# A change to a kernel

A Trainium2 kernel in Tile. Each change is traced through the code before it is run; then its result is given, and at the end why.

## The kernel

This version passes the check below.

~~~python
from contextlib import ExitStack
import concourse.bass as bass
import concourse.tile as tile
from concourse import mybir
from concourse.masks import make_identity
from concourse._compat import with_exitstack
F32 = mybir.dt.float32
BF = mybir.dt.bfloat16
I32 = mybir.dt.int32
AF = mybir.ActivationFunctionType
ALU = mybir.AluOpType
AX = mybir.AxisListType
PSUM = bass.MemoryType.PSUM
DRAM = bass.MemoryType.DRAM
EPS = 1e-5
def split_edges(n_edges):
    for p in range(128, 0, -1):
        if n_edges % p == 0:
            return p, n_edges // p
@with_exitstack
def general_path(
    ctx: ExitStack,
    tc: tile.TileContext,
    x: bass.AP,
    src: bass.AP,
    dst: bass.AP,
    edge_attr: bass.AP,
    edge_type: bass.AP,
    weights: bass.AP,
    roots: bass.AP,
    biases: bass.AP,
    edge_w: bass.AP,
    edge_b: bass.AP,
    out: bass.AP,
):
    nc = tc.nc
    P = 128
    N, D = x.shape
    E, A = edge_attr.shape
    L, R = weights.shape[:2]
    NT = (N + P - 1) // P
    NP = NT * P
    K = R * NP
    HI = K // P
    NLAST = N - (NT - 1) * P
    EP, ET = split_edges(E)
    S = P - 1
    T = 4 * ((E // S + 1 + 3) // 4)
    ROWS = T * S + 1
    A1 = A + 1
    W = A + 3
    PAD = float(K + 1)
    DC = D // P
    NB = (R + 1) * DC
    const = ctx.enter_context(tc.tile_pool(name="const", bufs=1))
    dram = ctx.enter_context(tc.tile_pool(name="dram", bufs=1, space=DRAM))
    table = dram.tile([ROWS, W], F32, name="table")
    attr_t = dram.tile([A1, T * P], F32, name="attr_t")
    sums = dram.tile([K, D], F32, name="sums")
    x_mid = [dram.tile([N, D], F32, name=f"x_mid{l}") for l in range(L - 1)]
    def unordered(ins, group, reason):
        tc.declare_no_dep(ins.ins, group=group, reason=reason)
        tc.add_to_no_dep_group(group, ins.ins)
    def after_all(ins, earlier):
        for e in earlier:
            tc.add_manual_dep(ins.ins, e.ins.name, mybir.DependencyInfo(
                mybir.DependencyClass.Sync, mybir.DependencyReason.DATA))
    ident = const.tile([P, P], F32, name="ident")
    make_identity(nc, ident)
    ident_b = const.tile([P, P], BF, name="ident_b")
    nc.vector.tensor_copy(ident_b, ident)
    iota_f = const.tile([P, P], F32, name="iota_f")
    nc.gpsimd.iota(iota_f, pattern=[[1, P]], base=0, channel_multiplier=0,
                   allow_small_or_imprecise_dtypes=True)
    rel = const.tile([P, P], F32, name="rel")
    nc.gpsimd.iota(rel, pattern=[[1, P]], base=0, channel_multiplier=-1,
                   allow_small_or_imprecise_dtypes=True)
    row_f = const.tile([P, 1], F32, name="row_f")
    nc.gpsimd.iota(row_f, pattern=[[1, 1]], base=0, channel_multiplier=1,
                   allow_small_or_imprecise_dtypes=True)
    before = const.tile([P, P], F32, name="before")
    nc.vector.tensor_scalar(before, rel, 0.0, None, op0=ALU.is_gt)
    after = const.tile([P, P], F32, name="after")
    nc.vector.tensor_scalar(after, rel, 0.0, None, op0=ALU.is_lt)
    shift = const.tile([P, P], F32, name="shift")
    nc.vector.tensor_scalar(shift, rel, 1.0, None, op0=ALU.is_equal)
    ones = const.tile([P, P], F32, name="ones")
    nc.vector.memset(ones, 1.0)
    b_sb = const.tile([1, L, D], F32, name="b_sb")
    nc.scalar.dma_start(b_sb, biases[None, :, :])
    ew_sb = const.tile([A1, D], F32, name="ew_sb")
    nc.scalar.dma_start(ew_sb[:A, :], edge_w)
    nc.scalar.dma_start(ew_sb[A:A1, :], edge_b[None, :])
    x0 = const.tile([P, NT, D], F32, name="x0")
    nc.vector.memset(x0[:, NT - 1, :], 0.0)
    if NT > 1:
        nc.scalar.dma_start(x0[:, :NT - 1, :],
                            x[:(NT - 1) * P, :].rearrange("(c p) d -> p c d", p=P))
    nc.scalar.dma_start(x0[:NLAST, NT - 1, :], x[(NT - 1) * P:, :])
    inv = const.tile([P, HI], F32, name="inv")
    src_i = const.tile([P, T], I32, name="src_i")
    seg = const.tile([P, T], F32, name="seg")
    row_i = const.tile([P, T], I32, name="row_i")
    GA = 8
    with tc.tile_pool(name="keys", bufs=1) as keys, tc.tile_pool(name="hot", bufs=3) as hot, \
            tc.tile_pool(name="hist", bufs=1, space=PSUM) as hist_p:
        zero = keys.tile([P, 2048], F32, name="zero")
        nc.gpsimd.memset(zero, 0.0)
        zeroed = []
        flat = sums.rearrange("(p a) d -> p (a d)", p=P)
        width = K * D // P
        for c0 in range(0, width, 2048):
            c1 = min(width, c0 + 2048)
            zeroed.append(nc.sync.dma_start(flat[:, c0:c1], zero[:, :c1 - c0]))
        pad = keys.tile([P, W], F32, name="pad")
        nc.vector.memset(pad, 0.0)
        nc.vector.memset(pad[:, A1:A1 + 1], PAD)
        nc.sync.dma_start(table[0:1, :], pad[:1, :])
        for r0 in range(E + 1, ROWS, P):
            r1 = min(ROWS, r0 + P)
            nc.sync.dma_start(table[r0:r1, :], pad[:r1 - r0, :])
        dst_i = keys.tile([EP, ET], I32, name="dst_i")
        nc.sync.dma_start(dst_i, dst.rearrange("(p t) -> p t", p=EP))
        typ_i = keys.tile([EP, ET], I32, name="typ_i")
        nc.sync.dma_start(typ_i, edge_type.rearrange("(p t) -> p t", p=EP))
        src_e = keys.tile([EP, ET], I32, name="src_e")
        nc.sync.dma_start(src_e, src.rearrange("(p t) -> p t", p=EP))
        lo_i = keys.tile([EP, ET], I32, name="lo_i")
        nc.vector.tensor_scalar(lo_i, dst_i, P - 1, None, op0=ALU.bitwise_and)
        hi_i = keys.tile([EP, ET], I32, name="hi_i")
        nc.vector.tensor_scalar(hi_i, dst_i, 7, None, op0=ALU.arith_shift_right)
        lo = keys.tile([EP, ET], BF, name="lo")
        nc.vector.tensor_copy(lo, lo_i)
        hi = keys.tile([EP, ET], BF, name="hi")
        nc.vector.scalar_tensor_tensor(hi, typ_i, float(NT), hi_i, op0=ALU.mult, op1=ALU.add)
        meta = keys.tile([EP, ET, 3], F32, name="meta")
        nc.vector.memset(meta[:, :, 0], 1.0)
        key = keys.tile([EP, ET], F32, name="key")
        nc.vector.scalar_tensor_tensor(key, typ_i, float(NP), dst_i, op0=ALU.mult, op1=ALU.add)
        nc.vector.tensor_scalar(meta[:, :, 1], key, 1.0, None, op0=ALU.add)
        nc.vector.tensor_copy(meta[:, :, 2], src_e)
        iota_b = keys.tile([P, HI if HI > P else P], BF, name="iota_b")
        nc.gpsimd.iota(iota_b, pattern=[[1, iota_b.shape[1]]], base=0, channel_multiplier=0,
                       allow_small_or_imprecise_dtypes=True)
        before_b = keys.tile([P, P], BF, name="before_b")
        nc.vector.tensor_copy(before_b, before)
        def one_hots(t0, g):
            oh_lo = hot.tile([EP, GA, P], BF, name="oh_lo")
            nc.vector.tensor_tensor(oh_lo[:, :g], iota_b[:EP, None, :P].to_broadcast([EP, g, P]),
                                    lo[:, t0:t0 + g, None].to_broadcast([EP, g, P]), op=ALU.is_equal)
            oh_hi = hot.tile([EP, GA, HI], BF, name="oh_hi")
            nc.vector.tensor_tensor(oh_hi[:, :g], iota_b[:EP, None, :HI].to_broadcast([EP, g, HI]),
                                    hi[:, t0:t0 + g, None].to_broadcast([EP, g, HI]), op=ALU.is_equal)
            return oh_lo, oh_hi
        count_p = hist_p.tile([P, HI], F32, name="count_p")
        for t0 in range(0, ET, GA):
            g = min(GA, ET - t0)
            oh_lo, oh_hi = one_hots(t0, g)
            for i in range(g):
                nc.tensor.matmul(count_p, oh_lo[:, i, :], oh_hi[:, i, :],
                                 start=(t0 + i == 0), stop=(t0 + i == ET - 1))
        count = keys.tile([P, HI], F32, name="count")
        nc.vector.tensor_copy(count, count_p)
        least1 = keys.tile([P, HI], F32, name="least1")
        nc.vector.tensor_scalar(least1, count, 1.0, None, op0=ALU.max)
        nc.vector.reciprocal(inv, least1)
        run_a = keys.tile([P, HI], F32, name="run_a")
        run_b = keys.tile([P, HI], F32, name="run_b")
        nc.vector.memset(run_a[:, 0:1], 0.0)
        nc.vector.tensor_copy(run_a[:, 1:], count[:, :HI - 1])
        cur, nxt, step = run_a, run_b, 1
        while step < HI:
            nc.vector.tensor_copy(nxt[:, :step], cur[:, :step])
            nc.vector.tensor_add(nxt[:, step:], cur[:, step:], cur[:, :HI - step])
            cur, nxt, step = nxt, cur, 2 * step
        first_p = hist_p.tile([P, HI], F32, name="first_p")
        nc.tensor.matmul(first_p, before, count, start=True, stop=False)
        nc.tensor.matmul(first_p, ones, cur, start=False, stop=True)
        first = keys.tile([P, HI], F32, name="first")
        nc.vector.tensor_copy(first, first_p)
        used_p = hist_p.tile([P, HI], F32, name="used_p")
        nc.tensor.matmul(used_p, ident, first, start=True, stop=False, skip_group_check=True)
        place = keys.tile([EP, ET], F32, name="place")
        puts = []
        place_i = keys.tile([EP, ET], I32, name="place_i")
        with tc.tile_pool(name="rank", bufs=3) as rank, \
                tc.tile_pool(name="rank_p", bufs=2, space=PSUM) as rank_p:
            for t0 in range(0, ET, GA):
                g = min(GA, ET - t0)
                rec = rank.tile([EP, GA, W], F32, name="rec", bufs=4)
                nc.sync.dma_start(rec[:, :g, :A],
                                  edge_attr.rearrange("(p t) a -> p t a", p=EP)[:, t0:t0 + g, :])
                nc.scalar.activation(rec[:, :g, A:], meta[:, t0:t0 + g, :], AF.Copy)
                oh_lo, oh_hi = one_hots(t0, g)
                for h0 in range(0, g, 4):
                    h = min(4, g - h0)
                    row_p = rank_p.tile([P, 4, P], F32, name="row_p")
                    for i in range(h):
                        c = t0 + h0 + i
                        nc.tensor.matmul(row_p[:, i, :EP], lo[:, c:c + 1].to_broadcast([EP, P]),
                                         ident_b[:EP, :EP], start=True, stop=True)
                    lo_t = rank.tile([P, 4, P], F32, name="lo_t")
                    nc.vector.tensor_scalar(lo_t[:, :h, :EP], row_p[:, :h, :EP], row_f, None,
                                            op0=ALU.is_equal)
                    same = rank.tile([EP, 4, P], BF, name="same")
                    nc.vector.tensor_tensor(
                        same[:, :h, :EP], row_p[:EP, :h, :EP],
                        lo[:, t0 + h0:t0 + h0 + h, None].to_broadcast([EP, h, EP]), op=ALU.is_equal)
                    nc.vector.tensor_mul(same[:, :h, :EP], same[:, :h, :EP],
                                         before_b[:EP, None, :EP].to_broadcast([EP, h, EP]))
                    for i0 in range(0, h, 2):
                        n = min(2, h - i0)
                        at_p = rank_p.tile([EP, 2, HI], F32, name="at_p")
                        for i in range(i0, i0 + n):
                            used = rank.tile([P, HI], F32, name="used", bufs=4)
                            nc.scalar.activation(used, used_p, AF.Copy)
                            j = h0 + i
                            nc.tensor.matmul(used_p, oh_lo[:, j, :], oh_hi[:, j, :], start=False,
                                             stop=(t0 + j == ET - 1), skip_group_check=True)
                            nc.tensor.matmul(at_p[:, i - i0, :], lo_t[:, i, :EP], used,
                                             start=True, stop=False)
                            nc.tensor.matmul(at_p[:, i - i0, :], same[:, i, :EP], oh_hi[:, j, :],
                                             start=False, stop=True)
                        mine = rank.tile([EP, 2, HI], F32, name="mine")
                        j = h0 + i0
                        nc.vector.tensor_mul(mine[:, :n], at_p[:, :n], oh_hi[:, j:j + n, :])
                        nc.vector.tensor_reduce(place[:, t0 + j:t0 + j + n], mine[:, :n], AX.X, ALU.add)
                nc.vector.tensor_scalar(place_i[:, t0:t0 + g], place[:, t0:t0 + g], 1.0, None, op0=ALU.add)
                for i in range(g):
                    put = nc.gpsimd.indirect_dma_start(
                        out=table[:, :],
                        out_offset=bass.IndirectOffsetOnAxis(ap=place_i[:, t0 + i:t0 + i + 1], axis=0),
                        in_=rec[:, i, :], in_offset=None)
                    unordered(put, "table", "each edge has a row of its own")
                    puts.append(put)
    with tc.tile_pool(name="prep1", bufs=1) as prep1, tc.tile_pool(name="prep", bufs=3) as prep, \
            tc.tile_pool(name="prep_p", bufs=2, space=PSUM) as prep_p:
        key1 = prep1.tile([P, T], F32, name="key1")
        for t0 in range(0, T, GA):
            g = min(GA, T - t0)
            rec = prep.tile([P, GA, W], F32, name="rec_s")
            got = nc.sync.dma_start(rec[:, :g, :], bass.AP(
                tensor=table.tensor, offset=table.offset + t0 * S * W, ap=[[W, P], [S * W, g], [1, W]]))
            after_all(got, puts)
            nc.vector.tensor_copy(key1[:, t0:t0 + g], rec[:, :g, A1])
            nc.vector.tensor_copy(src_i[:, t0:t0 + g], rec[:, :g, A1 + 1])
            turned = prep.tile([A1, GA, P], F32, name="turned")
            for h0 in range(0, g, 4):
                h = min(4, g - h0)
                turn_p = prep_p.tile([A1, 4, P], F32, name="turn_p")
                for i in range(h):
                    nc.tensor.transpose(turn_p[:, i, :], rec[:, h0 + i, :A1], ident)
                nc.scalar.activation(turned[:, h0:h0 + h, :], turn_p[:, :h, :], AF.Copy)
            nc.scalar.dma_start(attr_t[:, t0 * P:(t0 + g) * P],
                                turned[:, :g, :].rearrange("a g p -> a (g p)"))
        begins = prep1.tile([P, T, 2], F32, name="begins")
        for c0 in range(0, T, 512):
            c1 = min(T, c0 + 512)
            prev_p = prep_p.tile([P, 512], F32, name="prev_p")
            nc.tensor.matmul(prev_p[:, :c1 - c0], shift, key1[:, c0:c1], start=True, stop=True)
            nc.vector.tensor_tensor(begins[:, c0:c1, 0], key1[:, c0:c1], prev_p[:, :c1 - c0],
                                    op=ALU.not_equal)
            seg_p = prep_p.tile([P, 512], F32, name="prev_p")
            nc.tensor.matmul(seg_p[:, :c1 - c0], after, begins[:, c0:c1, 0], start=True, stop=True)
            nc.vector.tensor_copy(seg[:, c0:c1], seg_p[:, :c1 - c0])
        nc.vector.tensor_mul(begins[:, :, 1], begins[:, :, 0], key1)
        nowhere = prep1.tile([P, 1], F32, name="nowhere")
        nc.vector.tensor_scalar(nowhere, row_f, PAD, None, op0=ALU.add)
        minus = prep1.tile([P, 1], F32, name="minus")
        nc.vector.tensor_scalar(minus, nowhere, 1.0, -1.0, op0=ALU.add, op1=ALU.mult)
        done = prep1.tile([P, 1], F32, name="done")
        nc.vector.tensor_scalar(done, row_f, 0.0, None, op0=ALU.is_gt)
        for c0 in range(0, T, 200):
            c1 = min(T, c0 + 200)
            to_p = prep_p.tile([P, 200, 2], F32, name="to_p")
            for t0 in range(c0, c1, 4):
                h = min(4, c1 - t0)
                oh = prep.tile([P, 4, P], F32, name="oh_seg")
                nc.vector.tensor_tensor(oh[:, :h], iota_f[:, None, :].to_broadcast([P, h, P]),
                                        seg[:, t0:t0 + h, None].to_broadcast([P, h, P]), op=ALU.is_equal)
                for i in range(h):
                    nc.tensor.matmul(to_p[:, t0 + i - c0, :], oh[:, i, :], begins[:, t0 + i, :],
                                     start=True, stop=True)
            to = prep.tile([P, 200, 2], F32, name="to")
            nc.vector.tensor_copy(to[:, :c1 - c0], to_p[:, :c1 - c0])
            row_s = prep.tile([P, 200], F32, name="row_s")
            nc.vector.scalar_tensor_tensor(row_s[:, :c1 - c0], to[:, :c1 - c0, 0], minus,
                                           to[:, :c1 - c0, 1], op0=ALU.mult, op1=ALU.add)
            nc.vector.tensor_scalar(row_i[:, c0:c1], row_s[:, :c1 - c0], done, nowhere,
                                    op0=ALU.mult, op1=ALU.add)
    state = ctx.enter_context(tc.tile_pool(name="state", bufs=1))
    x_sb = state.tile([P, NT, D], F32, name="x_sb")
    edge = ctx.enter_context(tc.tile_pool(name="edge", bufs=3))
    wpool = ctx.enter_context(tc.tile_pool(name="wpool", bufs=1))
    node = ctx.enter_context(tc.tile_pool(name="node", bufs=1))
    eps = const.tile([P, 1], F32, name="eps")
    nc.vector.memset(eps, EPS)
    def edge_phase(l, x_rows, readers):
        with tc.tile_pool(name=f"edge_p{l}", bufs=3, space=PSUM) as edge_p:
            last, puts = None, []
            for t0 in range(0, T, 2):
                if t0 % GA == 0:
                    g = min(GA, T - t0)
                    at = edge.tile([A1, GA, P], F32, name="at", bufs=2)
                    nc.sync.dma_start(at[:, :g, :].rearrange("a g p -> a (g p)"),
                                      attr_t[:, t0 * P:(t0 + g) * P])
                xs = edge.tile([P, 2, D], F32, name="xs", bufs=2)
                ew_p = edge_p.tile([P, 2, D], F32, name="ew_p")
                for i in range(2):
                    t = t0 + i
                    nc.gpsimd.indirect_dma_start(
                        out=xs[:, i, :], out_offset=None, in_=x_rows[:, :],
                        in_offset=bass.IndirectOffsetOnAxis(ap=src_i[:, t:t + 1], axis=0))
                    nc.tensor.matmul(ew_p[:, i, :], at[:, t % GA, :], ew_sb, start=True, stop=True)
                oh = edge.tile([P, 2, P], F32, name="oh")
                nc.vector.tensor_tensor(oh, iota_f[:, None, :].to_broadcast([P, 2, P]),
                                        seg[:, t0:t0 + 2, None].to_broadcast([P, 2, P]), op=ALU.is_equal)
                prod = edge.tile([P, 2, D], F32, name="prod", bufs=2)
                nc.vector.tensor_mul(prod, ew_p, xs)
                msg = edge.tile([P, 2, D], F32, name="msg", bufs=2)
                nc.scalar.activation(msg, prod, AF.Relu)
                sum_p = edge_p.tile([P, 2, D], F32, name="sum_p")
                for i in range(2):
                    if last is None:
                        nc.vector.memset(msg[0:1, 0, :], 0.0)
                    else:
                        nc.vector.tensor_copy(msg[0:1, i, :], last)
                    nc.tensor.matmul(sum_p[:, i, :], oh[:, i, :], msg[:, i, :], start=True, stop=True)
                    last = sum_p[0:1, i, :]
                res = edge.tile([P, 2, D], F32, name="res", bufs=2)
                nc.scalar.activation(res, sum_p, AF.Copy)
                for i in range(2):
                    put = nc.gpsimd.indirect_dma_start(
                        out=sums[:, :],
                        out_offset=bass.IndirectOffsetOnAxis(ap=row_i[:, t0 + i:t0 + i + 1], axis=0),
                        in_=res[:, i, :], in_offset=None, bounds_check=K - 1, oob_is_err=False)
                    unordered(put, f"sums{l}", "each segment has a row of its own")
                    after_all(put, readers)
                    puts.append(put)
        return puts
    def load_weights(l):
        w_sb = wpool.tile([P, NB, D], F32, name="w_sb")
        nc.scalar.dma_start(w_sb[:, :R * DC, :], weights[l].rearrange("r (c p) e -> p (r c) e", p=P))
        nc.scalar.dma_start(w_sb[:, R * DC:, :], roots[l].rearrange("(c p) e -> p c e", p=P))
        return w_sb
    def node_phase(l, w_sb, x_in, x_out, puts):
        loads = []
        rows = sums.rearrange("(r c p) d -> c p r d", r=R, p=P)
        with tc.tile_pool(name=f"node_p{l}", bufs=2, space=PSUM) as node_p:
            for c in range(NT):
                n = P if c < NT - 1 else NLAST
                h = node.tile([P, R, D], F32, name="h", bufs=2)
                loads.append(nc.sync.dma_start(h, rows[c]))
                after_all(loads[-1], puts)
                hs = node.tile([P, R, D], F32, name="hs")
                nc.vector.tensor_mul(hs, h, inv[:, c::NT, None].to_broadcast([P, R, D]))
                t_p = node_p.tile([P, NB, P], F32, name="t_p")
                for k in range(NB):
                    r, d = divmod(k, DC)
                    block = hs[:, r, d * P:(d + 1) * P] if r < R else x_in[:, c, d * P:(d + 1) * P]
                    nc.tensor.transpose(t_p[:, k, :], block, ident)
                t_s = node.tile([P, NB, P], F32, name="t_s")
                nc.scalar.activation(t_s[:, :NB // 2], t_p[:, :NB // 2], AF.Copy)
                nc.vector.tensor_copy(t_s[:, NB // 2:], t_p[:, NB // 2:])
                o_p = node_p.tile([P, D], F32, name="o_p")
                for k in range(NB):
                    nc.tensor.matmul(o_p, t_s[:, k, :], w_sb[:, k, :], start=(k == 0), stop=False)
                nc.tensor.matmul(o_p, ones[0:1, :], b_sb[:, l, :], start=False, stop=True)
                nc.vector.scalar_tensor_tensor(x_sb[:, c, :], o_p, 0.0, x_in[:, c, :],
                                               op0=ALU.max, op1=ALU.add)
                if x_out is not None:
                    nc.scalar.dma_start(x_out[c * P:c * P + n, :], x_sb[:n, c, :])
                    continue
                y = node.tile([P, D], F32, name="y")
                nc.vector.tensor_add(y, x_sb[:, c, :], x0[:, c, :])
                stats = node.tile([P, nc.vector.BN_STATS_DIM], F32, name="stats")
                nc.vector.bn_stats(stats, y)
                mv = node.tile([P, nc.vector.BN_AGGR_DIM], F32, name="mv")
                nc.vector.bn_aggr(mv, stats)
                std = node.tile([P, 1], F32, name="std")
                nc.scalar.activation(std, mv[:, 1:2], AF.Sqrt, bias=eps)
                rstd = node.tile([P, 1], F32, name="rstd")
                nc.vector.reciprocal(rstd, std)
                o_s = node.tile([P, D], F32, name="o_s", bufs=2)
                nc.vector.tensor_scalar(o_s, y, mv[:, 0:1], rstd, op0=ALU.subtract, op1=ALU.mult)
                nc.sync.dma_start(out[c * P:c * P + n, :], o_s[:n, :])
        return loads
    readers = zeroed
    for l in range(L):
        w_sb = load_weights(l)
        puts = edge_phase(l, x if l == 0 else x_mid[l - 1], readers)
        readers = node_phase(l, w_sb, x0 if l == 0 else x_sb, x_mid[l] if l < L - 1 else None, puts)
@with_exitstack
def ordered_path(ctx, tc, x, edge_attr, weights, roots, biases, edge_w, edge_b, out, src_i, seg, place_i, consts, rows,
                 first_rows):
    nc = tc.nc
    P = 128
    N, D = x.shape
    E, A = edge_attr.shape
    L, R = weights.shape[:2]
    NT = (N + P - 1) // P
    T = (E + P - 1) // P
    T -= T % -2
    U = T // 2
    A1 = A + 1
    DC = D // P
    UP = P // 2
    WK = R * WIN
    AHEAD = 9
    order, _, moved, least, most = schedule(N, E, 1)
    reach = []
    for u, (lo, hi) in enumerate(zip(least, most)):
        if u < order[0]:
            reach.append((ASIDE + lo, ASIDE + hi))
        elif lo // RING == hi // RING:
            reach.append((lo % RING, hi % RING))
        else:
            reach.append((0, RING - 1))
    ident, ones, iota_w = consts
    dram = ctx.enter_context(tc.tile_pool(name="dram_o", bufs=1, space=DRAM))
    at_all = dram.tile([(U + GROUP - 1) // GROUP, P, GROUP * P], F32, name="at_all")
    x_mid = [dram.tile([N, D], F32, name=f"x_mid{l}") for l in range(L - 1)]
    big = ctx.enter_context(tc.tile_pool(name="big", bufs=1))
    ew_sb = big.tile([P, D], F32, name="ew_sb")
    for row in (0, UP):
        nc.scalar.dma_start(ew_sb[row:row + A, :], edge_w)
        nc.scalar.dma_start(ew_sb[row + A:row + A1, :], edge_b[None, :])
    x_all = big.tile([P, NT, D], F32, name="x_all")
    x_root = big.tile([P, ROOTS, D], F32, name="x_root")
    acc = big.tile([P, DC + 1, R, ASIDE + 2 * P + WIN], F32, name="acc")
    inv = big.tile([P, NT, R], F32, name="inv")
    zero = big.tile([P, 1], F32, name="zero_o")
    nc.vector.memset(zero, 0.0)
    eps = big.tile([P, 1], F32, name="eps")
    nc.vector.memset(eps, EPS)
    full_ones = big.tile([P, P], BF, name="full_ones")
    nc.vector.memset(full_ones, 1.0)
    ans = [big.tile([P, 4, 2, UP], F32, name=f"an{i}") for i in range(3)]
    for an in ans:
        nc.vector.memset(an, 0.0)
        nc.vector.memset(an[:, :, :, A:A1], 1.0)
    for c in range(DC + 1):
        if c < DC // 2:
            nc.vector.memset(acc[:, c], 0.0)
        else:
            nc.scalar.activation(acc[:, c].rearrange("p r n -> p (r n)"),
                                 zero.to_broadcast([P, R * (ASIDE + 2 * P + WIN)]), AF.Copy)
    nc.vector.memset(x_all[:, NT - 1, :], 0.0)
    edge = ctx.enter_context(tc.tile_pool(name="edge", bufs=2))
    wpool = ctx.enter_context(tc.tile_pool(name="wpool", bufs=1))
    o_pool = ctx.enter_context(tc.tile_pool(name="o_p", bufs=1, space=PSUM))
    r_pool = ctx.enter_context(tc.tile_pool(name="r_p", bufs=1, space=PSUM))
    groups = list(dict.fromkeys(u // 4 for u in order))
    at_groups = list(dict.fromkeys(u // GROUP for u in order))
    def first_of(p, n):
        return p == 0 or order[p - 1] // n != order[p] // n
    def last_of(p, n):
        return p == U - 1 or order[p + 1] // n != order[p] // n
    def load_attrs(g):
        an = ans[groups.index(g) % 3]
        t0 = 8 * g
        full = min(8, E // P - t0)
        if full > 0:
            nc.sync.dma_start(an.rearrange("p k i a -> p (k i) a")[:, :full, :A],
                              edge_attr[t0 * P:(t0 + full) * P, :].rearrange("(g p) a -> p g a", p=P))
        if 0 <= full < 8 and (t0 + full) * P < E:
            nc.sync.dma_start(an.rearrange("p k i a -> p (k i) a")[:E - (t0 + full) * P, full, :A],
                              edge_attr[(t0 + full) * P:, :])
    def load_x(c0):
        n = min(6, NT - 1 - c0)
        if n > 0:
            nc.scalar.dma_start(x_all[:, c0:c0 + n, :], x[c0 * P:(c0 + n) * P, :].rearrange("(c p) d -> p c d", p=P))
        if c0 + 6 >= NT - 1:
            last = N - (NT - 1) * P
            nc.scalar.dma_start(x_all[:last, NT - 1, :], x[N - last:, :])
    def load_root(l):
        r_sb = wpool.tile([P, DC, D], F32, name="r_sb")
        nc.sync.dma_start(r_sb, roots[l].rearrange("(c p) e -> p c e", p=P))
        b_sb = wpool.tile([P, D], F32, name="b_sb")
        nc.sync.dma_start(b_sb, biases[l:l + 1, :].to_broadcast([P, D]))
        return r_sb, b_sb
    def pairs_in(g):
        return min(GROUP, U - GROUP * g)
    def load_at(l, g):
        at = edge.tile([P, GROUP, P], F32, name="at", bufs=3)
        if l > 0:
            nc.sync.dma_start(at[:, :pairs_in(g)].rearrange("p k e -> p (k e)"), at_all[g, :, :pairs_in(g) * P])
        return at
    def layer(l, r_sb, b_sb, ats, pools):
        h_pool = pools.enter_context(tc.tile_pool(name="h_p", bufs=2 if l == 0 else 3, space=PSUM))
        ew_pool = pools.enter_context(tc.tile_pool(name="ew_p", bufs=3, space=PSUM))
        if l == 0:
            t_pool = pools.enter_context(tc.tile_pool(name="turn_p", bufs=1, space=PSUM))
        LAG = 1 if l == 0 else 2
        starts = schedule(N, E, LAG)[1]
        moved = schedule(N, E, LAG)[2]
        x_rows = x if l == 0 else x_mid[l - 1]
        w_sb = wpool.tile([P, R * DC, D], F32, name="w_sb")
        CH = DC + 1 if l == 0 else DC
        xs, ew_ps, ohs, h_ps, turns, o_ps, rs = {}, {}, {}, {}, {}, {}, {}
        x0s, mvs, oh_bs, t_ss, places = {}, {}, {}, {}, []
        r_next, ats_next = (None, None), {}
        def gather(u):
            p = order.index(u)
            if l == 0 and p < FIRST:
                xs[u // 2] = first_rows[u // 2]
            else:
                if first_of(p, 2):
                    xs[u // 2] = room(rows, D)
                gather_pair(nc, xs[u // 2], x_rows, src_i, u)
        def store_at(g):
            nc.sync.dma_start(at_all[g, :, :pairs_in(g) * P], ats[g][:, :pairs_in(g)].rearrange("p k e -> p (k e)"))
        def pairs_of(q):
            return range(min(2, U - 2 * q))
        def turn(q):
            turns[q] = t_pool.tile([P, 2, P], F32, name="turn_p")
            for k in pairs_of(q):
                nc.tensor.transpose(turns[q][:, k, :], ans[groups.index(q // 2) % 3][:, q % 2 * 2 + k].rearrange("p i a -> p (i a)"),
                                    ident)
        def keep_attrs(q):
            n = len(pairs_of(q))
            g = 2 * q // GROUP
            if g not in ats:
                ats[g] = load_at(0, g)
            nc.scalar.activation(ats[g][:, 2 * q % GROUP:2 * q % GROUP + n], turns[q][:, :n, :], AF.Copy)
        def make_ew(q):
            ew_ps[q] = {i: ew_pool.tile([P, 2, D], F32, name="ew_p") for i in (1, 0)}
            for k in pairs_of(q):
                for i in range(2):
                    nc.tensor.matmul(ew_ps[q][i][:, k, :],
                                     ats[2 * q // GROUP][i * UP:i * UP + A1, (2 * q + k) % GROUP, :],
                                     ew_sb[i * UP:i * UP + A1, :], start=True, stop=True)
        def weigh(q):
            n = len(pairs_of(q))
            for i in (1, 0):
                there = xs[q][:, :n, i, :]
                nc.vector.tensor_mul(there, ew_ps[q][i][:, :n, :], there)
        def bound(q):
            there = xs[q][:, :len(pairs_of(q))]
            nc.scalar.activation(there, there, AF.Relu)
        def one_hot(q):
            ohs[q] = edge.tile([P, 4, WK], F32, name="oh", bufs=3)
            n = 2 * len(pairs_of(q))
            for t in range(n):
                nc.vector.tensor_scalar(ohs[q][:, t, :], iota_w, seg[:, 4 * q + t:4 * q + t + 1], None,
                                        op0=ALU.is_equal)
            if l == 0:
                oh_bs[q] = edge.tile([P, 4, WK], BF, name="oh_b", bufs=3)
                nc.scalar.activation(oh_bs[q][:, :n], ohs[q][:, :n], AF.Copy)
        def reduce(u):
            h_ps[u] = h_pool.tile([P, DC + 1, WK], F32, name="h_p")
            for d in range(CH):
                for i in range(2):
                    nc.tensor.matmul(h_ps[u][:, d, :],
                                     xs[u // 2][:, u % 2, i, d * P:(d + 1) * P] if d < DC else full_ones,
                                     (ohs if d < DC else oh_bs)[u // 2][:, u % 2 * 2 + i, :],
                                     start=(i == 0), stop=(i == 1))
        def add(u):
            if places[:1] != [u // 8]:
                u0 = u // 8 * 8
                k = min(4, -(-(U - u0) // 2))
                _, packed = nc.values_load_multi_w_load_instructions(
                    place_i[0:1, u0 // 2:u0 // 2 + k], engines=[mybir.EngineType.DVE], min_val=0, max_val=PACK * PACK - 1,
                    skip_runtime_bounds_check_because="each half is a place in acc")
                places[:] = [u // 8]
                for v in packed:
                    places.extend([v & (PACK - 1), v >> PACK.bit_length() - 1])
            place = nc.s_assert_within(places[1 + u % 8], *reach[u],
                                       skip_runtime_bounds_check_because="it is a place in acc")
            there = acc[:, :CH, :, bass.ds(place, WIN)]
            nc.vector.tensor_tensor(there, h_ps[u][:, :CH].rearrange("p c (r w) -> p c r w", r=R), there, op=ALU.add)
        def root_turn(c):
            rs[c] = r_pool.tile([P, 2, DC * P], F32, name="r_p")
            for d in range(DC):
                nc.tensor.transpose(rs[c][:, 0, d * P:(d + 1) * P], x_all[:, c, d * P:(d + 1) * P], ident)
        def root_turned(c):
            t_ss[c] = edge.tile([P, DC, P], F32, name="t_s", bufs=1)
            nc.scalar.activation(t_ss[c], rs[c][:, 0, :], AF.Copy)
        def root_mul(c):
            for d in range(DC):
                nc.tensor.matmul(rs[c][:, 1, :], t_ss[c][:, d, :], r_sb[:, d, :], start=(d == 0), stop=(d == DC - 1))
        def root_keep(c):
            nc.vector.tensor_add(x_root[:, at_root[c], :], rs[c][:, 1, :], b_sb)
            if l == L - 1:
                nc.vector.tensor_add(x_all[:, c, :], x_all[:, c, :], x0s[c])
        def node_mul(c, part):
            n = min(P, N - c * P)
            slot = slot_of(c)
            o_p = o_ps[c, part] = (r_pool if part and c < 2 else o_pool).tile(
                [P, 2, D], F32, name="r_p" if part and c < 2 else "o_p")
            for j, r in enumerate(((0,), (1, 2))[part]):
                for d in range(DC):
                    nc.tensor.matmul(o_p[:n, j, :], acc[:, d, r, slot:slot + n], w_sb[:, r * DC + d, :],
                                     start=(d == 0), stop=(d == DC - 1))
            if l == 0 and part == 0:
                for r in range(R):
                    nc.tensor.transpose(o_p[:n, 1, r:r + 1], acc[0:1, DC, r, slot:slot + n], ident[0:1, 0:1])
        def slot_of(c):
            return c % (RING // P) * P if c > 1 else ASIDE + c * P
        def move():
            there = acc[:, :CH, :, ASIDE + P:ASIDE + 2 * P]
            nc.vector.tensor_add(there, there, acc[:, :CH, :, P:2 * P])
        def wrap():
            nc.vector.tensor_add(acc[:, :CH, :, :WIN], acc[:, :CH, :, :WIN], acc[:, :CH, :, RING:ASIDE])
        def clear(slot):
            nc.scalar.activation(acc[:, :CH, :, slot:slot + P],
                                 zero[:, :, None, None].to_broadcast([P, CH, R, P]), AF.Copy)
            if slot == 0:
                nc.scalar.activation(acc[:, :CH, :, RING:ASIDE], zero[:, :, None, None].to_broadcast([P, CH, R, WIN]),
                                     AF.Copy)
        def node_end(c, part):
            n = min(P, N - c * P)
            o_p = o_ps[c, part]
            if l == 0 and part == 0:
                nc.vector.tensor_scalar(inv[:n, c, :], o_p[:n, 1, :R], 1.0, None, op0=ALU.max)
                nc.vector.reciprocal(inv[:n, c, :], inv[:n, c, :])
            root = x_root[:n, at_root[c], :]
            for j, r in enumerate(((0,), (1, 2))[part]):
                nc.vector.scalar_tensor_tensor(root, o_p[:n, j, :], inv[:n, c, r:r + 1], root, op0=ALU.mult, op1=ALU.add)
            if part == 0:
                return
            nc.vector.scalar_tensor_tensor(x_all[:n, c, :], root, 0.0, x_all[:n, c, :], op0=ALU.max, op1=ALU.add)
            if l < L - 1:
                nc.sync.dma_start(x_mid[l][c * P:c * P + n, :], x_all[:n, c, :])
                return
            stats = edge.tile([P, nc.vector.BN_STATS_DIM], F32, name="stats")
            nc.vector.bn_stats(stats[:n], x_all[:n, c, :])
            mv = mvs[c] = edge.tile([P, nc.vector.BN_AGGR_DIM + 1], F32, name="mv")
            nc.vector.bn_aggr(mv[:n, :nc.vector.BN_AGGR_DIM], stats[:n])
        def deviate(c):
            n = min(P, N - c * P)
            nc.scalar.activation(mvs[c][:n, 2:3], mvs[c][:n, 1:2], AF.Sqrt, bias=eps[:n])
        def norm(c):
            n = min(P, N - c * P)
            mv = mvs[c]
            nc.vector.reciprocal(mv[:n, 1:2], mv[:n, 2:3])
            nc.vector.tensor_scalar(x_all[:n, c, :], x_all[:n, c, :], mv[:n, 0:1], mv[:n, 1:2],
                                    op0=ALU.subtract, op1=ALU.mult)
            nc.sync.dma_start(out[c * P:c * P + n, :], x_all[:n, c, :])
        def load_x0(c):
            n = min(P, N - c * P)
            x0s[c] = edge.tile([P, D], F32, name="x0", bufs=2)
            if n < P:
                nc.vector.memset(x0s[c], 0.0)
            nc.sync.dma_start(x0s[c][:n, :], x[c * P:c * P + n, :])
        node_at = {s: c for c, s in enumerate(starts)}
        turns_of = [node_at[s] for s in sorted(node_at)]
        at_root = {c: j % ROOTS for j, c in enumerate(turns_of)}
        root_at = {}
        for j, c in enumerate(turns_of):
            step = max(3 + int((U - 110) * (1 - (1 - j / NT) ** 0.5)), max(root_at, default=-1) + 4)
            if j >= ROOTS:
                step = max(step, starts[turns_of[j - ROOTS]] + 4)
            assert step + 5 <= starts[c]
            root_at[step] = c
        for it in range(-11, max(starts) + 7):
            def pair(k):
                return order[it + k] if 0 <= it + k < U else None
            if pair(AHEAD) is not None:
                gather(pair(AHEAD))
            if l == 0 and pair(11) is not None and first_of(it + 11, 4):
                load_attrs(pair(11) // 4)
            if l > 0 and pair(AHEAD) is not None and pair(AHEAD) // GROUP not in ats:
                ats[pair(AHEAD) // GROUP] = load_at(l, pair(AHEAD) // GROUP)
            if l == 0 and it >= -4 and (it + 4) % 20 == 0 and (it + 4) // 20 * 6 < NT - 1:
                load_x((it + 4) // 20 * 6)
            if it == 10:
                nc.sync.dma_start(w_sb, weights[l].rearrange("r (c p) e -> p (r c) e", p=P))
            if l == L - 1 and it + 2 in root_at:
                load_x0(root_at[it + 2])
            if l < L - 1 and it == U - 10:
                r_next = load_root(l + 1)
            if l < L - 1 and U <= it < U + 2:
                ats_next[at_groups[it - U]] = load_at(l + 1, at_groups[it - U])
            if pair(4) is not None and first_of(it + 4, 2):
                make_ew(pair(4) // 2)
            if pair(0) is not None:
                reduce(pair(0))
            if pair(-LAG) is not None:
                add(pair(-LAG))
            if pair(3) is not None and first_of(it + 3, 2):
                weigh(pair(3) // 2)
                bound(pair(3) // 2)
            if l == 0:
                for k, work in ((6, keep_attrs), (7, turn)):
                    if pair(k) is not None and first_of(it + k, 2):
                        work(pair(k) // 2)
                if pair(4) is not None and last_of(it + 4, GROUP):
                    store_at(pair(4) // GROUP)
            if it in root_at:
                root_turn(root_at[it])
            if it - 1 in root_at:
                root_turned(root_at[it - 1])
            if it - 2 in root_at:
                root_mul(root_at[it - 2])
            if it - 3 in root_at:
                root_keep(root_at[it - 3])
            if it == moved:
                move()
            if it - 2 == moved:
                clear(P)
            if it + 1 in node_at and slot_of(node_at[it + 1]) == 0:
                wrap()
            if it in node_at:
                node_mul(node_at[it], 0)
            if it - 1 in node_at:
                node_end(node_at[it - 1], 0)
            if it - 2 in node_at:
                node_mul(node_at[it - 2], 1)
            if it - 3 in node_at:
                node_end(node_at[it - 3], 1)
                clear(slot_of(node_at[it - 3]))
            if it - 4 in node_at and l == L - 1:
                deviate(node_at[it - 4])
            if it - 5 in node_at and l == L - 1:
                norm(node_at[it - 5])
            if pair(2) is not None and first_of(it + 2, 2):
                one_hot(pair(2) // 2)
        return (*r_next, ats_next)
    with tc.manual_schedule():
        state = (*load_root(0), {})
        for l in range(L):
            with ExitStack() as pools:
                state = layer(l, *state, pools)
WIN = 40
RING = 1024
ASIDE = RING + WIN
ROOTS = 28
GROUP = 8
ROWS = 8
FIRST = 6
PACK = 2048
ASTRAY = 1024
def schedule(N, E, lag):
    P = 128
    U = -(-E // (2 * P))
    NT = -(-N // P)
    done = []
    for c in range(NT):
        edges = E * min(1.0, (P * (c + 1) / N) ** 0.5)
        done.append(U if c == NT - 1 else min(U, -(-int(edges) // (2 * P)) + 4))
    K = -(-done[0] // GROUP) * GROUP
    order = list(range(K, U)) + list(range(K - 1, -1, -1))
    moved = done[1] - K + lag
    starts = [0] * NT
    step = moved
    for c in range(2, NT):
        step = starts[c] = max(done[c] - K + lag + 1, step + 4)
    whole = U - int(0.55 * K)
    starts[1] = max(whole + lag, step + 4)
    starts[0] = max(U + lag - 1, starts[1] + 4)
    node = lambda e: int(N * min(1.0, max(0.0, e / E)) ** 2)
    least = [node(2 * P * u - ASTRAY) for u in range(U)]
    most = [node(2 * P * u + ASTRAY) for u in range(U)]
    for p, u in enumerate(order, lag):
        if u >= K:
            assert all(p <= starts[c] or least[u] >= P * (c + 1) for c in range(2, NT))
            assert p <= moved or least[u] >= 2 * P
            assert all(p < starts[c] or least[u] >= P * c for c in range(8, NT, 8))
            for b in range(RING // P + 1, (most[u] + WIN - 1) // P + 1):
                assert (moved + 2 if b - RING // P == 1 else starts[b - RING // P] + 3) < p
        else:
            assert most[u] <= 2 * P and (p <= starts[1] or most[u] + WIN <= P)
    return order, starts, moved, least, most
def room(rows, D):
    return rows.tile([128, 2, 2, D], F32, name="xs", bufs=ROWS)
def gather_pair(nc, xs, x_rows, src_i, u):
    for i in range(2):
        nc.gpsimd.indirect_dma_start(
            out=xs[:, u % 2, i, :], out_offset=None, in_=x_rows[:, :],
            in_offset=bass.IndirectOffsetOnAxis(ap=src_i[:, 2 * u + i:2 * u + i + 1], axis=0))
@with_exitstack
def kernel_body(ctx, tc, x, src, dst, edge_attr, edge_type, weights, roots, biases, edge_w,
                            edge_b, out):
    nc = tc.nc
    P = 128
    N, D = x.shape
    E = src.shape[0]
    NT = (N + P - 1) // P
    J = 7
    Q = -(-E // (P * J))
    TC = Q * J
    T = (E + P - 1) // P
    T -= T % -2
    U = T // 2
    WK = 3 * WIN
    K = schedule(N, E, 1)[0][0]
    keep = ctx.enter_context(tc.tile_pool(name="keep", bufs=1))
    ident = keep.tile([P, P], F32, name="ident_o")
    make_identity(nc, ident)
    ones = keep.tile([1, P], F32, name="ones_o")
    nc.vector.memset(ones, 1.0)
    iota_w = keep.tile([P, WK], F32, name="iota_w")
    nc.gpsimd.iota(iota_w, pattern=[[1, WK]], base=0, channel_multiplier=0,
                   allow_small_or_imprecise_dtypes=True)
    src_i = keep.tile([P, TC], I32, name="src_io")
    seg = keep.tile([P, TC], F32, name="seg_o")
    place_i = keep.tile([1, (U + 1) // 2], I32, name="place_i")
    flag = keep.tile([1, 1], I32, name="flag")
    rows = ctx.enter_context(tc.tile_pool(name="rows", bufs=ROWS))
    with tc.tile_pool(name="look", bufs=1) as look, tc.tile_pool(name="look_p", bufs=2, space=PSUM) as look_p, \
            tc.manual_schedule():
        full, rest = divmod(E, P * J)
        raws, raws_f = {}, {}
        def load(ap, pad, name, queue):
            raw = raws[name] = look.tile([Q, P * J], I32, name=name + "_raw")
            whole = full - full % 32
            if rest:
                nc.vector.memset(raw[whole:, :], pad)
            for q0, q1 in ((0, whole), (whole, full)):
                if q0 < q1:
                    queue.dma_start(raw[q0:q1, :], ap[q0 * P * J:q1 * P * J].rearrange("(q n) -> q n", q=q1 - q0))
            if rest:
                queue.dma_start(raw[full:full + 1, :rest], ap[full * P * J:].rearrange("(o n) -> o n", o=1))
        def cast(name):
            raws_f[name] = look.tile([Q, J, P], F32, name=name + "_rf")
            nc.vector.tensor_copy(raws_f[name].rearrange("q j p -> q (j p)"), raws[name])
        def by_tile(name):
            turned = look.tile([P, Q, J], F32, name=name + "_t")
            for j0 in range(0, J, 4):
                h = min(4, J - j0)
                turn = look_p.tile([P, 4, Q], F32, name="turn")
                for j in range(h):
                    nc.tensor.transpose(turn[:, j, :], raws_f[name][:, j0 + j, :], ident[:Q, :Q])
                nc.scalar.activation(turned.rearrange("p q j -> p j q")[:, j0:j0 + h, :], turn[:, :h, :], AF.Copy)
            return turned.rearrange("p q j -> p (q j)")
        load(src, 0, "src", nc.sync)
        load(dst, 0, "dst", nc.scalar)
        load(edge_type, 1000, "typ", nc.sync)
        limits = look.tile([1, 2, U], F32, name="limits")
        nc.gpsimd.iota(limits, pattern=[[2 * ASTRAY, 2], [2 * P, U]], base=-ASTRAY, channel_multiplier=0,
                       allow_small_or_imprecise_dtypes=True)
        ends = look.tile([P, 4], F32, name="ends")
        nc.vector.memset(ends, 0.0)
        base_i = look.tile([1, U + 1], I32, name="base_i")
        nc.vector.memset(base_i, 0)
        nc.vector.tensor_scalar(limits, limits, 0.0, float(E), op0=ALU.max, op1=ALU.min)
        nc.vector.scalar_tensor_tensor(limits, limits, N / E ** 2, limits, op0=ALU.mult, op1=ALU.mult)
        cast("src")
        src_t = by_tile("src")
        cast("dst")
        nc.vector.tensor_copy(src_i, src_t)
        first_rows = {}
        for u in schedule(N, E, 1)[0][:FIRST]:
            if u // 2 not in first_rows:
                first_rows[u // 2] = room(rows, D)
            gather_pair(nc, first_rows[u // 2], x, src_i, u)
        dst_t = by_tile("dst")
        base = look.tile([1, U], F32, name="base")
        nc.vector.tensor_scalar(base, dst_t[0:1, 0:2 * U:2], float(N - 1), 0.0, op0=ALU.min, op1=ALU.max)
        base_p = look_p.tile([P, 512], F32, name="base_p", bufs=1)
        nc.tensor.matmul(base_p[:, :U], ones, base, start=True, stop=True)
        nc.vector.tensor_sub(limits[:, 0, :], limits[:, 0, :], base)
        nc.vector.scalar_tensor_tensor(limits[:, 1, :], base, 0.01, limits[:, 1, :], op0=ALU.add, op1=ALU.subtract)
        astray = look.tile([1, 1], F32, name="astray")
        nc.vector.tensor_reduce(astray, limits, AX.XY, ALU.max)
        off = look.tile([P, TC], F32, name="off")
        nc.vector.tensor_tensor(off[:, :2 * U].rearrange("p (u i) -> p u i", i=2),
                                dst_t[:, :2 * U].rearrange("p (u i) -> p u i", i=2),
                                base_p[:, :U, None].to_broadcast([P, U, 2]), op=ALU.subtract)
        tiles, last = divmod(E, P)
        nc.vector.tensor_reduce(ends[:, 0:1], off[:, :tiles], AX.X, ALU.max)
        nc.vector.tensor_reduce(ends[:, 2:3], off[:, :tiles], AX.X, ALU.min)
        if last:
            nc.vector.tensor_copy(ends[:last, 3:4], off[:last, tiles:tiles + 1])
            nc.vector.tensor_copy(ends[:last, 1:2], ends[:last, 3:4])
            nc.vector.tensor_tensor(ends[:last, 2:3], ends[:last, 2:3], ends[:last, 3:4], op=ALU.min)
        beyond = look.tile([P, 1], F32, name="beyond")
        nc.vector.tensor_tensor(beyond, ends[:, 0:1], ends[:, 1:2], op=ALU.max)
        nc.vector.tensor_scalar(beyond, beyond, float(1 - WIN), None, op0=ALU.add)
        nc.vector.scalar_tensor_tensor(beyond, ends[:, 2:3], -1.0, beyond, op0=ALU.mult, op1=ALU.max)
        beyond_p = look_p.tile([1, P], F32, name="beyond_p", bufs=1)
        nc.tensor.transpose(beyond_p, beyond, ident)
        worst = look.tile([1, 1], F32, name="worst")
        nc.vector.tensor_reduce(worst, beyond_p, AX.X, ALU.max)
        nc.vector.tensor_tensor(worst, worst, astray, op=ALU.max)
        nc.vector.tensor_scalar(flag, worst, 0.0, None, op0=ALU.is_gt)
        cast("typ")
        typ_t = by_tile("typ")
        nc.vector.tensor_copy(base_i[:, :U], base)
        ring_i = look.tile([1, U + 1], I32, name="ring_i")
        nc.vector.tensor_scalar(ring_i, base_i, RING - 1, None, op0=ALU.bitwise_and)
        ring = look.tile([1, U + 1], F32, name="ring")
        nc.vector.tensor_copy(ring, ring_i)
        nc.vector.tensor_scalar(ring[:, :K], base[:, :K], float(ASIDE), None, op0=ALU.add)
        place = look.tile([1, (U + 1) // 2], F32, name="place")
        nc.vector.scalar_tensor_tensor(place, ring[:, 1::2], float(PACK), ring[:, 0:U:2], op0=ALU.mult, op1=ALU.add)
        nc.vector.tensor_copy(place_i, place)
        nc.vector.scalar_tensor_tensor(seg[:, :2 * U], typ_t[:, :2 * U], float(WIN), off[:, :2 * U],
                                       op0=ALU.mult, op1=ALU.add)
    unordered = nc.values_load(flag[0:1, 0:1], min_val=0, max_val=1)
    with tc.If(unordered == 0):
        ordered_path(tc, x, edge_attr, weights, roots, biases, edge_w, edge_b, out, src_i, seg, place_i,
                     (ident, ones, iota_w), rows, first_rows)
    with tc.If(unordered > 0):
        general_path(tc, x, src, dst, edge_attr, edge_type, weights, roots, biases, edge_w, edge_b, out)
_INS = ['x', 'src', 'dst', 'edge_attr_32', 'edge_type_3', 'L0_gnn_weights', 'L0_gnn_roots',
        'L0_gnn_biases', 'L0_gnn_edge_w', 'L0_gnn_edge_b']
def kernel(**inputs):
    import numpy as _np
    import concourse.bacc as _bacc
    import concourse.tile as _tile
    from concourse import mybir as _mybir
    from concourse.bass_utils import run_bass_kernel_spmd as _run
    nc = _bacc.Bacc("TRN2", target_bir_lowering=False, num_devices=1)
    arrays, args = {}, []
    for name in _INS:
        a = _np.ascontiguousarray(inputs[name])
        arrays[f"in_{name}_dram"] = a
        args.append(nc.dram_tensor(f"in_{name}_dram", a.shape, _mybir.dt.from_np(a.dtype),
                                   kind="ExternalInput").ap())
    shape = tuple(inputs["x"].shape)
    args.append(nc.dram_tensor("out_0_dram", shape, _mybir.dt.float32, kind="ExternalOutput").ap())
    with _tile.TileContext(nc) as tc:
        kernel_body(tc, *args)
    r = _run(nc, [arrays], core_ids=[0])
    return r.results[0]["out_0_dram"]
~~~

## The check

Each version is built for the chip and then run in the instruction-level simulator with its race detector on. The run must end, and the outputs must be finite and agree with the reference within bounds. A version can fail by a data race, a semaphore race, a deadlock, NaN or inf, wrong values, a read of memory that it has not written, or a refusal by the build. The simulator fills memory that was never written with NaN and refuses most reads of bytes that still belong to an earlier tile. Tile gives a tile its slot at its first write; tiles of one tag take their slots in the order in which the code first writes them, while other ready work may be reordered; a deadlock over slots is found when the kernel is built.

## Change 1, to the kernel above

~~~diff
--- before.py
+++ after.py
@@ -672,15 +672,13 @@
                 r_next = load_root(l + 1)
             if l < L - 1 and U <= it < U + 2:
                 ats_next[at_groups[it - U]] = load_at(l + 1, at_groups[it - U])
-            if pair(4) is not None and first_of(it + 4, 2):
-                make_ew(pair(4) // 2)
             if pair(0) is not None:
                 reduce(pair(0))
             if pair(-LAG) is not None:
                 add(pair(-LAG))
-            if pair(3) is not None and first_of(it + 3, 2):
-                weigh(pair(3) // 2)
-                bound(pair(3) // 2)
+            if pair(2) is not None and first_of(it + 2, 2):
+                weigh(pair(2) // 2)
+                bound(pair(2) // 2)
             if l == 0:
                 for k, work in ((6, keep_attrs), (7, turn)):
                     if pair(k) is not None and first_of(it + k, 2):
@@ -714,8 +712,10 @@
                 deviate(node_at[it - 4])
             if it - 5 in node_at and l == L - 1:
                 norm(node_at[it - 5])
-            if pair(2) is not None and first_of(it + 2, 2):
-                one_hot(pair(2) // 2)
+            if pair(4) is not None and first_of(it + 4, 2):
+                make_ew(pair(4) // 2)
+            if pair(3) is not None and first_of(it + 3, 2):
+                one_hot(pair(3) // 2)
         return (*r_next, ats_next)
     with tc.manual_schedule():
         state = (*load_root(0), {})
~~~

### Trace

1. Hunks in order.
 - Hunk 1: `make_ew` leaves its place ahead of `reduce`. `weigh` and `bound` go from `pair(3)` to `pair(2)`. These touch tag `ew_p` (3 PSUM slots) and tag `xs` (8 slots, updated in place).
 - Hunk 2: `make_ew` keeps `pair(4)` but now stands at the end of the iteration. `one_hot` goes from `pair(2)` to `pair(3)`. These touch `at`, `ew_p`, `oh` and, in layer 0, `oh_b` (3 slots each).

2. Producer to consumer, for a group q whose first order position is p.
 - Layer 0: turn at p-7, keep_attrs at p-6, make_ew at the end of p-4, weigh and bound at p-2, one_hot at the end of p-3, reduce at p and p+1.
 - Gathers come at p-9 and p-8, so both halves of `xs[q]` are issued before weigh at p-2 reads them.
 - `ats[g]` is filled by `keep_attrs` at p-6, or in later layers by `load_at` at the group's p-9, the first two groups by the layer before.
 - Every dictionary entry (`ew_ps[q]`, `xs[q]`, `ohs[q]`) exists before it is read.

3. First trips, p=0. The loop begins at -11: turn at -7, keep at -6, make_ew at -4, one_hot at -3, weigh at -2, reduce at 0. `pair(k)` needs `0 <= it+k`, and `first_of(0)` is true, so none of the new guards misses its first group. At the end, a last group at U-2 gets make_ew at U-6, one_hot at U-5 and weigh at U-4. The loop runs well past these.

4. Does `ew_p` fit in three slots now that its life is two iterations? make_ew(q) takes two tiles at the end of p-4. Both are read by weigh(q) at p-2, and make_ew(q+1) comes at the end of p-2, after that read. Two tiles are live at most. The move to the end of the iteration closes this for whole groups.

5. The seam in `order` is harder. K is a multiple of 8, so the descending part starts with a full group. If U is odd, the group of pair U-1 has one member, and its position p is followed by the next group q' at p+1.
 - make_ew(q) is at the end of p-4, make_ew(q') at the end of p-3, weigh(q) at p-2.
 - Four tiles are wanted of three, so the second tile of q' waits for a release by a weigh(q) coded later.
 - The shapes are not printed, so U's parity is unknown.

6. Can that wait close a cycle? The PE stops inside make_ew(q') at p-3. The VectorE work ahead of weigh(q) is mainly as follows.
 - add at p-2 reads, with LAG 1, the h_p of position p-3, reduced at the top of p-3 and so already ahead on the PE. With LAG 2 it is older.
 - one_hot(q) at the end of p-3 needs the `oh` slot of the group three back, whose last reduce has been issued by then.
 - root_keep and node_end use PE results from earlier iterations.
 - weigh(q) itself needs make_ew(q), already issued, and gathers whose `xs` slots were freed by reduces far back.
 No edge leads to PE work after make_ew(q'), so no engine cycle exists. The old text also had make_ew(q') at p-3 ahead of weigh(q) at p-3, the same kind of forward release. Its acceptance shows that either U is even or the builder resolves such a wait.

7. `oh` and `oh_b`: written at the end of p-3, last read by reduce at p+1.
 - Group q+2 is written at the end of p+1, after that reduce, while q+1 dates from p-1. Three slots suffice.
 - At an odd seam, the slots at the end of p-2 hold q-1, q and q'. Group q-1 is freed at p-1, and the following group is written at the end of p. Still three.
 - The layer 0 ScalarE copy follows its VectorE writes and has its own slots.

8. `at`, three slots: the last make_ew of a group starting at a is at a+2. The tile two groups on is loaded at a+7 in later layers, or written at a+10 in layer 0. `store_at` at `pair(4)` now precedes make_ew in the text, but both only read `ats`, and keep_attrs wrote it at p-6. A short group before the seam leaves three tiles live at most.

9. `xs`: the life from p-9 to p+1 is unchanged, since reduce is the last reader. Weigh at p-2 writes in place, bound follows on ScalarE in the same step, and reduce at p reads two iterations later. These are tracked accesses to one tile.

10. PSUM banks: h 2, ew 3, turn 1, o 1, r 1 give 8 in layer 0, unchanged. Each tile has its own bank, so matmul writes and VectorE reads of different ew tiles do not collide. Operands and engines are as before, and SBUF sizes do not move. Each ew matmul is a single start and stop group, so the Trainium skill's page "PSUM — Partial Sum Buffer" raises no open accumulation group here.

11. Weighing: dataflow order, prologue, slots and banks all hold. The riskiest access is the write of the second `ew_p` tile at an odd seam. `weigh(pair(2) // 2)`, whose predecessors all depend on earlier PE work, releases it. The forecast is a pass, with a slot deadlock at that seam as the remaining risk.

Verdict before the run: it passes the check (chance of passing: 82 in 100).

### Result

The version passed the check. It also gave the right result on a Trainium2 chip.

## Why change 1 passed

A near version deadlocked:

~~~text
DeadlockException: Deadlock detected!
Tile ew_p_19701 (needed by I-19704, InstMatmult from kernel.py::530) is waiting for a slot of tag 'ew_p' (without tag= or offset=, a tile's tag is its name) of pool 'ew_p' (bufs=3); all of that tag's slots are held by ew_p_19673, ew_p_19674, ew_p_19702.
Tile xs_19714 (needed by I-19717, InstDMACopy from kernel.py::769) is waiting for a slot of tag 'xs' (without tag= or offset=, a tile's tag is its name) of pool 'rows' (bufs=8); all of that tag's slots are held by xs_122, xs_135, xs_148, xs_19499, xs_19544, xs_19567, xs_19612, xs_19661.
If the tiles on a line above must be live at the same time, raise bufs= for their tag or give some of them another tag.
[cut]
~~~

From that version to this one:

~~~diff
--- before.py
+++ after.py
@@ -675,6 +675,4 @@
             if pair(0) is not None:
                 reduce(pair(0))
-            if pair(4) is not None and first_of(it + 4, 2):
-                make_ew(pair(4) // 2)
             if pair(-LAG) is not None:
                 add(pair(-LAG))
@@ -715,4 +713,6 @@
             if it - 5 in node_at and l == L - 1:
                 norm(node_at[it - 5])
+            if pair(4) is not None and first_of(it + 4, 2):
+                make_ew(pair(4) // 2)
             if pair(3) is not None and first_of(it + 3, 2):
                 one_hot(pair(3) // 2)
~~~

The tight place is tag `ew_p`, with three slots. `make_ew(q)` fills two tiles, and `weigh(q)` now reads them two iterations later, at p-2. That is the same iteration in which `make_ew(q+1)` wants two more. In this version `weigh(pair(2) // 2)` stands earlier in the loop body than `make_ew(pair(4) // 2)`. Both old tiles therefore have their last read written before the new first write, and two are live at most for full groups.

The near version had `make_ew` ahead of `add` and `weigh`. There the demand at p-2 was four tiles of three. The message shows such a demand, four of three: ew_p_19673 and ew_p_19674 are likely the older group's pair. ew_p_19702 is the new i=0 tile, and ew_p_19701 (i=1, created first by `for i in (1, 0)`, written second) finds no slot. The `xs` line is likely a consequence, since gathers ran on while no group was finished.

The rule comes from the code: under `tc.manual_schedule()`, a release written after the claim does not rescue it when an edge leads from the release, or from work ahead of it on its engine, to work after the claim on the claim's engine. Why the builder could not reach the later `weigh` is not shown, as the message is cut. Before the change, `weigh` at `pair(3)` came one iteration before the next group's `make_ew`.

The trace in hindsight. Step 4 holds: `make_ew(q+1)` comes "after that read", two tiles live. Step 6 is the deciding one. Its test, "No edge leads to PE work after make_ew(q')", "so no engine cycle exists", clears a forward release. The near version asks for four tiles of three too, and it deadlocked, with `node_mul` after `make_ew` on the PE and `add`, which writes the `acc` that `node_mul` reads, ahead of `weigh(q)`. Step 5's count for an odd U, four of three, is right. It would arise here and equally in the passing kernel, where `weigh(q)` at p-3 also follows `make_ew(q')`. Step 6's reading that the builder resolves such a wait is the likely protection; the shapes are not printed, so whether U was odd in the run is not shown. The result settles slots, banks and prologue for the tested shape only.

To carry over. When a consumer is moved later in a `tc.manual_schedule()` loop, count the tag's live tiles at each new first write, and check that the last read freeing a slot is written above it, or that no edge leads from that read, or from work ahead of it on its engine, to work after the write on the write's engine. Absence of an engine cycle is what makes a later-written release safe, so follow every edge, those on `acc` too.
